# A change to a kernel

A Trainium2 kernel in raw Bass. Each change is traced through the code before it is run; then its result is given, and at the end why.

## The inputs

From the reference program:

~~~python
kernel_name = 'mk_flamingo_gated_d2_seqx_r4_119c44'
~~~

The reference program's inputs, by name, type and shape:

~~~text
x: float32 [4, 512, 256]
ctx_1024: float32 [4, 1601, 256]
g_xattn: float32 [2]
g_ffn: float32 [2]
L0_xattn_Wq_c: float32 [256, 256]
L0_xattn_bq_c: float32 [256]
L0_xattn_Wk_s: float32 [256, 256]
L0_xattn_bk_s: float32 [256]
L0_xattn_Wv_s: float32 [256, 256]
L0_xattn_bv_s: float32 [256]
L0_xattn_Wq_s: float32 [256, 256]
L0_xattn_bq_s: float32 [256]
L0_xattn_Wk_c: float32 [256, 256]
L0_xattn_bk_c: float32 [256]
L0_xattn_Wv_c: float32 [256, 256]
L0_xattn_bv_c: float32 [256]
L0_xattn_Wg: float32 [256, 512]
L0_xattn_bg: float32 [256]
L0_ffn_router_w: float32 [256, 8]
L0_ffn_up_w: float32 [8, 256, 1024]
L0_ffn_down_w: float32 [8, 1024, 256]
L1_xattn_Wq: float32 [256, 256]
L1_xattn_bq: float32 [256]
L1_xattn_Wk: float32 [256, 256]
L1_xattn_bk: float32 [256]
L1_xattn_Wv: float32 [256, 256]
L1_xattn_bv: float32 [256]
L1_xattn_Wo: float32 [256, 256]
L1_xattn_bo: float32 [256]
L1_ffn_gate_w: float32 [256, 8]
L1_ffn_gate_b: float32 [8]
L1_ffn_w1: float32 [8, 256, 1024]
L1_ffn_b1: float32 [8, 1024]
L1_ffn_w2: float32 [8, 1024, 256]
L1_ffn_b2: float32 [8, 256]
~~~

## The kernel

This version passes the check below. Parts that the changes do not touch are left out, as marked.

~~~python
from contextlib import ExitStack
import numpy as np
import concourse.bass as bass
from concourse import mybir
F32 = mybir.dt.float32
F16 = mybir.dt.float16
I32 = mybir.dt.int32
F32R = mybir.dt.float32r
ALU = mybir.AluOpType
ACT = mybir.ActivationFunctionType
AX = mybir.AxisListType
P = 128
BATCH, TOK, D = 4, 512, 256
CTX = 1601
KD = D // P
# ... lines 16 to 25 left out
E, H = 8, 1024
HT = H // P
TOP = (4, 2)
EPS = 1e-5
SCALE = 1.0 / float(np.sqrt(np.float32(D)))
BLOCK = 256
BT = BLOCK // P
NB = BATCH * TOK // BLOCK
M = NB * BT
SPARE = BATCH * TOK
ROWS = SPARE + BLOCK
ROW = D + E
STAGE = 1024
NSTAGE = 3
_COLS = [
    ("bq_c", KD), ("bv_s", KD), ("bq_s", KD), ("bk_c", KD), ("bv_c", KD), ("bg", KD),
    ("bq1", KD), ("bv1", KD), ("b1", E * HT), ("mixing", 2 * TT), ("gates", 4),
    ("lower", E * E), ("token", NT), ("spare", BT), ("gate_b", E), ("bk_s", KD), ("bk1", KD), ("router0", KD * E), ("router1", KD * E),
    ("bo", D), ("ident", P),
# ... lines 45 to 54 left out
class Queue:
    def __init__(self, sem):
        self.sem, self.steps, self.count = sem, [], 0
    def do(self, step, after=()):
        need = {}
        for sem, value in after:
            if value > need.get(sem.name, (None, 0))[1]:
                need[sem.name] = (sem, value)
        self.steps.append((step, list(need.values())))
        self.count += 1
        return (self.sem, self.count)
    def plain(self, step):
        self.steps.append(("plain", step))
    def only_if(self, register, above):
        self.steps.append(("if", register, above, self.count))
    def end_ifs(self):
        self.steps.append(("end", self.count))
    def last(self):
        return (self.sem, self.count)
# ... lines 74 to 76 left out
    def _emit(self, engine, passed, depth):
        while self.at < len(self.steps):
# ... lines 79 to 84 left out
            elif entry[0] == "if":
                _, register, above, count = entry
# ... lines 87 to 89 left out
                if end > count:
                    with engine.Else():
                        if count:
                            engine.wait_ge(self.sem, count)
                        engine.nop().then_inc(self.sem, end - count)
# ... lines 95 to 97 left out
            else:
                step, need = entry
                for sem, value in need:
                    if passed.get(sem.name, 0) < value:
                        engine.wait_ge(sem, value)
                        passed[sem.name] = value
                step(engine).then_inc(self.sem, 1)
class Loads:
    def __init__(self):
        self.steps, self.total = [], {}
    def do(self, dst, src, sem, after=()):
        self.total[sem.name] = self.total.get(sem.name, 0) + 16
        self.steps.append((dst, src, sem, list(after)))
        return (sem, self.total[sem.name])
    def emit(self, engine):
        passed = {}
        for dst, src, sem, after in self.steps:
            for s, value in after:
# ... lines 116 to 118 left out
            engine.dma_start(dst, src).then_inc(sem, 16)
# ... lines 120 to 122 left out
        self.ready, self.free = [], []
# ... lines 124 to 132 left out
class Ring:
    def __init__(self, bufs):
        self.bufs, self.n = bufs, 0
    def take(self):
        b = self.bufs[self.n % len(self.bufs)]
        self.n += 1
        return b
def build(nc, t, out):
    ctx = ExitStack()
    with ctx:
        def sem(name):
            return ctx.enter_context(nc.semaphore(name))
        pe, act, dve, pool = (Queue(sem(f"{n}_steps")) for n in ("pe", "act", "dve", "pool"))
        loads = Loads()
        engines = (pe, act, dve, pool)
        def sb(name, shape, dtype=F32, stack=ctx):
            return stack.enter_context(nc.sbuf_tensor(name, shape, dtype))
        def pair(name, shape, stack=ctx):
            hi, lo = sb(name + "_hi", shape, F32R, stack), sb(name + "_lo", shape, F32R, stack)
            whole = tuple(slice(None) for _ in shape)
# ... lines 153 to 156 left out
        b2 = sb("b2", [E, D])
        stage = sb("stage", [P, NSTAGE, STAGE])
# ... lines 159 to 161 left out
        half = sb("half_consts", [P, 3 * P + M], F16)
        before, ones, places, tiles_m = (half[:, i * P:i * P + n] for i, n in enumerate((P, P, P, M)))
# ... lines 164 to 191 left out
        norm_in, norm_out = Norm("norm_in"), Norm("norm_out")
        s_small, s_b2 = sem("small_in"), sem("b2_in")
        s_half = sem("half_in")
        s_x = [sem(f"x_in{b}") for b in range(3)]
        s_rows = [sem(f"rows_out{i}") for i in range(2)]
        s_acc = [sem(f"residual_out{i}") for i in range(2)]
        slots = Ring([Buf(stage[:, i, :]) for i in range(NSTAGE)])
        for i, s in enumerate(slots.bufs):
            s.sem = sem(f"stage{i}_in")
        def col(name, i=None, n=1):
            a, b = COL[name]
            return small[:, a:b] if i is None else small[:, a + i:a + i + n]
        ident = col("ident")
        t_small = loads.do(small[:, :], t["small"], s_small)
        rows_d = [nc.dram_tensor(f"rows{i}", (ROWS, ROW), F32, kind="Internal").ap() for i in range(2)]
        acc_d = [nc.dram_tensor("residual0", (ROWS, D), F32, kind="Internal").ap(), out]
        t_half, t_b2 = (s_half, 16), (s_b2, 16)
        def later_loads():
            loads.do(half[:, :], t["half"], s_half)
            loads.do(b2[:, :], t["b2"], s_b2)
            zeros = f32(turned.hi).rearrange("p k t -> p (k t)")[:, 0:BT * ROW].rearrange("p (t d) -> p t d", t=BT)
            t_zero = dve.do(lambda e: e.memset(zeros, 0.0))
            for i in range(2):
                for d, w, q in ((rows_d[i], ROW, s_rows[i]), (acc_d[i], D, s_acc[i])):
                    turned.free.append(loads.do(d[SPARE:ROWS, :].rearrange("(t p) d -> p t d", p=P), zeros[:, :, 0:w],
                                                q, [t_zero]))
        t_mh = pool.do(lambda e: e.memset(minus_half[:, :], -0.5))
        t_tanh = act.do(lambda e: e.activation(tanh_g[:, :], col("gates"), ACT.Tanh), [t_small])
        t_bg = dve.do(lambda e: e.tensor_scalar(half_bg[:, :], col("bg"), 0.5, None, ALU.mult), [t_small])
        t_bo = dve.do(lambda e: e.tensor_scalar(col("bo"), col("bo"), tanh_g[:, 1:2], None, ALU.mult), [t_tanh])
        t_sp = dve.do(lambda e: e.tensor_copy(small_p.hi, small[:, PAIRED[0]:PAIRED[1]]), [t_small])
        t_sp = dve.do(lambda e: e.tensor_tensor(small_p.lo, small[:, PAIRED[0]:PAIRED[1]], f32(small_p.hi),
                                                ALU.subtract), [t_sp])
        small_p.ready = [t_sp]
# ... lines 226 to 242 stand in the diff
            return mm
        def split(src, hi, lo, after, bias=None):
            if bias is None:
                a = act.do(lambda e: e.activation(hi, src, ACT.Copy), after)
                return dve.do(lambda e: e.tensor_tensor(lo, src, f32(hi), ALU.subtract), [a, *after])
            a = act.do(lambda e: e.activation(hi, src, ACT.Identity, bias=bias), after)
            return dve.do(lambda e: e.scalar_tensor_tensor(lo, src, bias, f32(hi), ALU.add, ALU.subtract), [a, *after])
        def norm_measure(nb, x, ready):
            for i in range(TT):
                v = dve.do(lambda e, i=i: e.bn_stats(nb.stats[:, i, :], x.ap[:, i, :]), [*ready, *nb.free])
            for i in range(TT):
                v = dve.do(lambda e, i=i: e.bn_aggr(nb.moments[:, i, :], nb.stats[:, i, :]), [v])
            v = dve.do(lambda e: e.tensor_scalar(nb.rstd[:, :], nb.moments[:, :, 1], EPS, None, ALU.add), [v])
            nb.ready = [pool.do(lambda e: e.tensor_tensor(nb.rstd[:, :], nb.rstd[:, :], minus_half[:, :], ALU.pow), [v, t_mh])]
        def norm_apply(nb, x):
            for i in range(TT):
                v1 = dve.do(lambda e, i=i: e.tensor_scalar(xn.ap[:, i, 0:D], x.ap[:, i, :], nb.moments[:, i, 0:1],
                                                           nb.rstd[:, i:i + 1], ALU.subtract, ALU.mult),
                            [*nb.ready, *x.ready, *xn.free])
            xn.ready, xn.free, nb.free = [v1], [], [v1]
        def norm_turn(dst, banks):
            made = []
            for k in range(KD):
                bank = banks.take()
                def turn(e, k=k, bank=bank):
                    for i in range(TT):
                        mm = e.transpose(bank.ap[:, i * P:(i + 1) * P], xn.ap[:, i, k * P:(k + 1) * P], ident)
                    return mm
                m = pe.do(turn, [*xn.ready, *bank.free])
                bank.free = [split(bank.ap, dst.hi[:, k, :], dst.lo[:, k, :], [m, *dst.free])]
                made += bank.free
            xn.free = [m]
            dst.ready, dst.free = made, []
        def barrier():
            return [q.last() for q in engines]
        class Operands:
            def __init__(self, layer, free):
                n = f"a{layer}_"
                self.layer, self.stack = layer, ExitStack()
                self.weights = pair(n + "weights", [P, t[f"aw{layer}"].shape[1]], self.stack)
                self.ctx_c = pair(n + "ctx_cols", [P, KD, CTXP], self.stack)
                self.ctx_r = pair(n + "ctx_rows", [P, CT, D], self.stack)
                for b in (self.weights, self.ctx_c, self.ctx_r):
# ... lines 286 to 308 stand in the diff
            st = ExitStack()
            two_way = layer == 0
            n = f"a{layer}_"
            gate_col = tanh_g[:, 2 * 0 + layer:2 * 0 + layer + 1]
            weights, ctx_c, ctx_r, w_ready = ops.weights, ops.ctx_c, ops.ctx_r, ops.w_ready
            xl = pair(n + "xl", [P, KD, TOK], st)
            y = None if two_way else pair(n + "y", [P, KD, TOK], st)
            s0, s1, s3, s4 = (pair(n + f"cols{i}", [P, KD, TOK], st) for i in range(4))
            s2 = turned
            probs = Ring([Buf(sb(n + f"probs{i}", [P, CTXP], F32, st)[:, :]) for i in range(2)])
            pt = Ring([pair(n + f"probs_t{i}", [P, TOK], st) for i in range(3)])
            pt_tail = pair(n + "probs_t_tail", [P, P], st)
            mixed = Ring([Buf(sb(n + f"mixed{i}", [P, D], F32, st)[:, :]) for i in range(2)])
            work = Buf(sb(n + "work", [P, KD, TOK], F32, st)[:, :, :])
            pc = Buf(sb(n + "pc", [P, TT, TOK], F32, st)[:, :, :]) if two_way else None
            xs_ = [Buf(sb(n + f"x{i}", [P, TT, D], F32, st)[:, :, :]) for i in range(2 if two_way else 3)]
            rrow = work.ap[0:1, 0, :]
            rcol = Buf(sb(n + "rcol", [P, TT], F32, st)[:, :])
            NS = 4
            cells = [[Buf(sb(n + f"cell{i}_{j}", [P, 2], F32, st)[:, :]) for j in range(NS)] for i in range(4)]
            top, nbias, sums, rinv = (Ring(c) for c in cells)
            everything = [xl, s0, s1, s3, s4, *xs_, work, rcol, *probs.bufs, *pt.bufs, pt_tail, *mixed.bufs]
            everything += [b for c in cells for b in c] + ([pc] if two_way else [y])
            for b in everything:
                b.free = list(start)
            s2.free = [*s2.free, *start]
            bank = [Buf(ps[:, i, :]) for i in range(8)]
            for b in bank:
                b.free = list(start)
            banks = Ring(bank[4:7])
            mix_bank = bank[7]
            score_banks = bank[:4]
            def wt(i, k, a=0, n=P):
                o = (i * KD + k) * D + a
                return weights.hi[:, o:o + n], weights.lo[:, o:o + n]
# ... lines 344 to 350 stand in the diff
                made = []
                for m in range(KD):
                    bk = banks.take()
                    def mms(e, m=m, bk=bk):
                        for k in range(KD):
                            mm = three(e, bk.ap, wt(w, k, m * P), (src.hi[:, k, :], src.lo[:, k, :]), k == 0, k == KD - 1)
                        return mm
                    p = pe.do(mms, [*w_ready[w // 2], *src.ready, *bk.free])
                    bk.free = [split(bk.ap, dst.hi[:, m, :], dst.lo[:, m, :], [p, *dst.free], bias and bias(m))]
                    made += bk.free
                src.free = [p]
                dst.ready, dst.free = made, []
                return p
            def query_bias(q, name):
                bk = banks.take()
                def mms(e):
                    for k in range(KD):
                        mm = three(e, bk.ap[0:1, :], pcol(name, k, 1), (q.hi[:, k, :], q.lo[:, k, :]), k == 0, k == KD - 1)
                    return mm
                p = pe.do(mms, [*small_p.ready, *q.ready, *bk.free])
                a = act.do(lambda e: e.activation(rrow, bk.ap[0:1, :], ACT.Copy), [p, *work.free])
                bk.free = [a]
                bk2 = banks.take()
                def turn(e):
                    for i in range(TT):
                        mm = e.transpose(bk2.ap[:, i:i + 1], rrow[:, i * P:(i + 1) * P], ident[0:1, 0:1])
                    return mm
                p2 = pe.do(turn, [a, *bk2.free])
                work.free = [p2]
                v = dve.do(lambda e: e.tensor_copy(rcol.ap, bk2.ap[:, 0:TT]), [p2, *rcol.free])
                bk2.free = [v]
                rcol.ready, rcol.free = [v], []
                return p
            class Tile:
# ... lines 385 to 420 left out
            groups = [list(range(a, min(a + TT, CT))) for a in range(0, CT, TT)]
            def turn_probs(o):
                o.turned = []
                for kts in groups:
# ... lines 425 to 434 left out
                    o.turned.append((kts, dst, w, dst.ready))
                o.p.free = [p]
            def mix(o):
                for kts, dst, w, ready in o.turned:
                    def mms(e, kts=kts, dst=dst, w=w):
                        for j, kt in enumerate(kts):
                            c = slice(j * P, (j + 1) * P)
                            mm = three(e, mix_bank.ap[:, 0:D], (dst.hi[0:w, c], dst.lo[0:w, c]),
# ... lines 443 to 451 left out
                a = act.do(lambda e: e.activation(o.mixed.ap, mix_bank.ap[:, 0:D], ACT.Copy, scale=o.rinv.ap[:, 0:1]),
# ... lines 453 to 469 left out
            def attend(g, dst, fill):
                tiles = []
                for i in range(TT + 2):
                    if 1 <= i <= TT:
                        turn_probs(tiles[i - 1])
                    if i < TT:
                        tiles.append(scores(i, g))
# ... lines 477 to 486 left out
            def load_x(b):
                xb = xs_[b % len(xs_)]
                src = x_d[b * TOK:(b + 1) * TOK, :].rearrange("(t p) d -> p t d", p=P)
                xb.ready, xb.free = [loads.do(xb.ap, src, s_x[b % len(xs_)], [*xb.free, *x_there])], []
# ... lines 491 to 504 left out
            fills = [[] for _ in range(SLOTS)]
            xb = load_x(0)
            to_load = []
            norm_measure(norm_in, xb, xb.ready)
            if two_way:
                ops.load_weights(0, act, dve)
                to_load = ops.context(0, act, dve)
# ... lines 512 to 517 left out
            if two_way:
                start_loads(1)
                ops.load_weights(WKC // 2, act, dve)
                fills[0] += [lambda: start_loads(2), lambda: start_loads(CTX_R - 2), later_loads]
                fills[1] += [lambda: ops.load_weights(WV // 2)]
                fills[2] += [lambda: ops.load_weights(WG // 2)]
            x_next = None
            for b in range(BATCH):
                more = b + 1 < BATCH
                def back_keys():
                    project(WKC, xl, s3, lambda m: col("bk_c", m))
                    made = []
                    for h in range(2):
                        bk = banks.take()
                        def mms(e, h=h, bk=bk):
                            for j in range(2):
                                c = slice((2 * h + j) * P, (2 * h + j + 1) * P)
                                for k in range(KD):
                                    mm = three(e, bk.ap[:, j * D:(j + 1) * D], (xl.hi[:, k, c], xl.lo[:, k, c]),
                                               wt(WVC, k, 0, D), k == 0 and j == 0, k == KD - 1)
                            return mm
                        p = pe.do(mms, [*w_ready[WVC // 2], *xl.ready, *bk.free])
                        bk.free = [split(bk.ap, s0.hi[:, h, :], s0.lo[:, h, :], [p, *s0.free])]
                        made += bk.free
                    s0.ready, s0.free, xl.free = made, [], [p]
# ... lines 543 to 548 left out
                if more:
# ... lines 550 to 552 left out
                    fills[TT - 1 if two_way else 0].append(next_x)
                    fills[TT].append(lambda: norm_measure(norm_in, x_next, x_next.ready))
                    fills[TT + 1].append(lambda: norm_apply(norm_in, x_next))
                    if not two_way:
                        to_load += ops.context(b + 1)
# ... lines 558 to 561 left out
                attend(gs[b % 2], s2, lambda i: [piece() for piece in fills[i]])
                fills = [[] for _ in range(SLOTS)]
                if more and two_way:
                    to_load += ops.context(b + 1)
                if two_way:
# ... lines 567 to 612 left out
                    def turn_pc(j):
# ... lines 614 to 621 left out
                        turned_pc.append((dst, p))
                    turn_pc(0)
                    turn_pc(1)
                    for j in range(TT):
                        dst = turned_pc[j][0]
                        def mms(e, j=j, dst=dst):
                            for m in range(KD):
                                o = (j % 2) * D + m * P
# ... lines 630 to 639 left out
                    made = []
                    for m in range(KD):
                        acc[m].free = [split(acc[m].ap, s3.hi[:, m, :], s3.lo[:, m, :], [p, *s3.free], col("bv_c", m))]
                        made += acc[m].free
                    s3.ready, s3.free = made, []
# ... lines 645 to 650 left out
                    made = []
                    gate_banks = [banks.take() for _ in range(KD)]
                    for src, f0 in ((s1, 0), (s3, KD)):
                        for m in range(KD):
                            bk = gate_banks[m]
                            def mms(e, m=m, bk=bk, src=src, f0=f0):
                                for k in range(KD):
                                    o = (WG * KD + f0 + k) * D + m * P
                                    mm = three(e, bk.ap, (weights.hi[:, o:o + P], weights.lo[:, o:o + P]),
                                               (src.hi[:, k, :], src.lo[:, k, :]), f0 + k == 0, f0 + k == 2 * KD - 1)
                                return mm
                            p = pe.do(mms, [*w_ready[WG // 2], *src.ready, *(bk.free if f0 == 0 else [])])
                            if f0:
# ... lines 664 to 667 left out
                                made.append(a)
                    t_gate = p
                    v = dve.do(lambda e: e.scalar_tensor_tensor(diff, work.ap, 1.0, diff, ALU.add, ALU.mult),
                               [*made, t_diff])
# ... lines 672 to 680 left out
                    for h in range(2):
                        bk = banks.take()
                        def turn(e, h=h, bk=bk):
                            for j in range(2):
                                c = slice((2 * h + j) * P, (2 * h + j + 1) * P)
                                for k in range(KD):
                                    o = j * D + k * P
# ... lines 688 to 698 left out
                else:
                    xl_b = xls[b % 2]
                    start_loads(1)
                    made = []
                    for m in range(KD):
# ... lines 704 to 708 left out
                        p = pe.do(mms, [*w_ready[WV // 2], *s2.ready, *bk.free])
# ... lines 710 to 715 left out
                        made.append(split(work.ap[:, m, :], y.hi[:, m, :], y.lo[:, m, :], [v, *y.free]))
                    s2.free = [p]
                    xl_b.free = [*xl_b.free, v]
                    work.free = made
                    y.ready, y.free = made, []
# ... lines 721 to 724 left out
                    def output(xb=xb):
                        for h in range(2):
                            bk = banks.take()
                            def mms(e, h=h, bk=bk):
                                for j in range(2):
                                    c = slice((2 * h + j) * P, (2 * h + j + 1) * P)
                                    for k in range(KD):
                                        mm = three(e, bk.ap[:, j * D:(j + 1) * D], (y.hi[:, k, c], y.lo[:, k, c]),
                                                   wt(WO, k, 0, D), k == 0 and j == 0, k == KD - 1)
                                return mm
                            p = pe.do(mms, [*w_ready[WO // 2], *y.ready, *bk.free])
# ... lines 736 to 744 left out
                pieces = route(layer, b, xb, banks)
# ... lines 746 to 752 left out
                if more:
                    for i in range(2):
                        fills[i].append(lambda: start_loads(1))
                    for i, piece in enumerate(pieces):
                        fills[i].append(piece)
                    xb = x_next
            if not two_way:
                pieces.pop(0)()
# ... lines 761 to 765 left out
        def route(layer, b, xb, banks):
# ... lines 767 to 769 left out
            def find_logits():
                norm_turn(turned, banks)
                bk = banks.take()
                def mms(e):
                    for k in range(KD):
                        mm = three(e, bk.ap[0:E, :], pcol(f"router{layer}", k * E, E),
# ... lines 776 to 781 left out
            def choose():
# ... lines 783 to 789 left out
                if layer == 0:
# ... lines 791 to 808 left out
                s["chosen"] = v = dve.do(lambda e: e.tensor_scalar(ch, rank[:, :, :], float(TOP[layer]), None, ALU.is_lt), [v])
# ... lines 810 to 815 left out
            def weigh():
                gate_col = tanh_g[:, 2 + layer:3 + layer]
                weights = xn.ap[:, :, D:ROW]
# ... lines 819 to 821 left out
                s["weights"] = dve.do(lambda e: e.scalar_tensor_tensor(
                    weights, logits[:, :, :], gate_col, total[:, :].unsqueeze(2).to_broadcast([P, TT, E]),
                    ALU.mult, ALU.mult), [v, t_tanh, *xn.ready])
                dst = rows_d[layer][b * TOK:(b + 1) * TOK, :].rearrange("(t p) d -> p t d", p=P)
                xn.free = [*xn.free, loads.do(dst, xn.ap, s_rows[layer], [s["weights"], *xn.ready])]
                if layer == 0:
# ... lines 828 to 853 left out
            def send_residual():
                dst = acc_d[layer][b * TOK:(b + 1) * TOK, :].rearrange("(t p) d -> p t d", p=P)
                xb.free = [loads.do(dst, xb.ap, s_acc[layer], xb.ready)]
            def turn_weights():
                bk = banks.take()
                def turn(e):
                    for i in range(TT):
                        mm = e.transpose(bk.ap[0:E, i * P:(i + 1) * P], xn.ap[:, i, D:ROW], ident)
                    return mm
                p = pe.do(turn, [s["weights"], *bk.free])
                xn.free.append(p)
                s["turned"] = act.do(lambda e: e.activation(logits_row, bk.ap[0:E, :], ACT.Copy), [p, *routed])
                bk.free = [s["turned"]]
            def add_biases():
                for h in range(2):
                    bk = banks.take()
                    def mms(e, h=h, bk=bk):
                        for j in range(2):
                            c = slice((2 * h + j) * P, (2 * h + j + 1) * P)
                            mm = e.matmul(bk.ap[:, j * D:(j + 1) * D], logits_row[:, c], b2[:, :],
# ... lines 874 to 904 left out
            def weigh_and_place():
                weigh()
                if layer == 1:
                    turn_weights()
                mark(0)
            def put_first():
                if layer == 1:
# ... lines 912 to 918 left out
            def put_rest():
                put(2)
                put(3)
            assert TT == 4
            return [find_logits, choose, weigh_and_place, put_first, put_second, put_rest]
        def finish_lists(banks):
            bk = banks.take()
            p = pe.do(lambda e: e.matmul(bk.ap[:, 0:E], ones, earlier[:, NT, :], start=True, stop=True,
                                         skip_group_check=True), [*routed, *bk.free])
            c = dve.do(lambda e: e.tensor_copy(counts_i[:, :], bk.ap[0:1, 0:E]), [p, *routed])
            bk.free = [c]
            spare = col("spare").unsqueeze(1).to_broadcast([P, E * NB, BT])
            ls = lists[:, :].rearrange("p (a t) -> p a t", t=BT)
            t_ = place3.rearrange("p (a t) -> p a t", t=BT)
            v = dve.do(lambda e: e.scalar_tensor_tensor(t_, ls, 0.0, spare, ALU.is_equal, ALU.mult), [*routed])
            v = dve.do(lambda e: e.scalar_tensor_tensor(list_i[:, :], lists[:, :], -1.0, place3, ALU.add, ALU.add), [v])
            return [v], [c]
        def experts(layer, start, pieces, bank, banks, prefetch):
            st = ExitStack()
            n = f"m{layer}_"
            gelu = (ACT.Gelu_apprx_tanh, ACT.Gelu)[layer]
            up_d, down_d = t[f"up{layer}"], t[f"down{layer}"]
            ups = [pair(n + f"up{i}", [P, KD, H], st) for i in range(2)]
            downs = [pair(n + f"down{i}", [P, HT, D], st) for i in range(2)]
            firsts, others = ([Buf(sb(n + f"{w}{i}", [P, BT, ROW], F32, st)[:, :, :]) for i in range(2)]
                              for w in ("first_block", "other_block"))
            for i in range(2):
                firsts[i].sem, others[i].sem = sem(n + f"first_in{i}"), sem(n + f"other_in{i}")
                firsts[i].count = 0
            xt = pair(n + "xt", [P, KD, BLOCK], st)
            act_out = Ring([Buf(sb(n + f"act_out{i}", [P, BLOCK], F32, st)[:, :]) for i in range(3)])
            hidden = [pair(n + f"hidden{f}", [P, BLOCK], st) for f in range(HT)]
            y = Buf(sb(n + "y", [P, BT, D], F32, st)[:, :, :])
            w_now, w_prev = (Buf(sb(n + f"w{i}", [P, BT], F32, st)[:, :]) for i in range(2))
            i_now, i_prev, i_out = (Buf(sb(n + f"i{i}", [P, BT], I32, st)[:, :]) for i in range(3))
            more_slots = [Buf(sb(n + f"stage{i}", [P, STAGE], F32, st)[:, :]) for i in range(1 if prefetch else 3)]
            for i, b in enumerate(more_slots):
                b.sem, b.free = sem(n + f"stage{i}_in"), list(start)
            own_slots, slots.bufs = slots.bufs, slots.bufs + more_slots
            def free_memory(*bufs):
# ... lines 959 to 976 stand in the diff
            list_ready, counts_ready = finish_lists(banks)
            s_add = sem(n + "added")
            rows_ready = (s_rows[layer], loads.total[s_rows[layer].name])
            acc_ready = (s_acc[layer], loads.total[s_acc[layer].name])
            start = [*start, *barrier(), rows_ready, acc_ready]
            free_memory(*firsts, *others, xt, *act_out.bufs, *hidden, y, w_now, w_prev, i_now, i_prev, i_out)
            up_banks = Ring(bank[0:5])
            x_bank, y_bank = bank[5], bank[6]
            for b in bank:
                b.free = [*b.free, *start]
            def counters(e, r):
                for key in ("adds", "others0", "others1"):
                    r[key] = e.alloc_register(n + key)
                    e.reg_mov(r[key], 0)
            pool.plain(counters)
            def others_in(i):
                def step(e):
                    e.wait_ge(others[i].sem, e.snap(pool.registers[f"others{i}"]))
                    e.wait_ge(pool.sem, before_step)
                    return e.nop()
                before_step = pool.count
                return pool.do(step)
            def gather_done(e_, j):
                g = others[j % 2] if j else firsts[e_ % 2]
                g.ready = [others_in(j % 2) if j else (g.sem, g.count)]
                return g
            def gather(e_, j):
                g = others[j % 2] if j else firsts[e_ % 2]
                rows = [list_i[:, e_ * M + j * BT + i:e_ * M + j * BT + i + 1] for i in range(BT)]
                def step(e):
                    for i in range(BT):
                        e.indirect_dma_start(out=g.ap[:, i, :], out_offset=None, in_=rows_d[layer],
                                             in_offset=bass.IndirectOffsetOnAxis(ap=rows[i], axis=0)).then_inc(g.sem, 16)
                    if j:
                        r = pool.registers[f"others{j % 2}"]
                        e.reg_add(r, r, 16 * BT)
                    e.wait_ge(pool.sem, before_step)
                    return e.nop()
                landed = []
                if j and not (e_ == 0 and j <= 2):
                    landed = [others_in(j % 2)]
                before_step = pool.count
                pool.do(step, [*list_ready, rows_ready, *landed, *g.free])
                if j == 0:
                    g.count += 16 * BT
            def add_done():
                def step(e):
                    e.wait_ge(s_add, e.snap(pool.registers["adds"]))
                    e.wait_ge(pool.sem, before_step)
# ... lines 1026 to 1028 left out
            def add():
                def step(e):
                    for i in range(BT):
                        e.indirect_dma_start(out=acc_d[layer], out_offset=bass.IndirectOffsetOnAxis(ap=i_out.ap[:, i:i + 1], axis=0),
                                             in_=y.ap[:, i, :], in_offset=None, compute_op=ALU.add).then_inc(s_add, 16)
                    e.reg_add(pool.registers["adds"], pool.registers["adds"], 16 * BT)
                    e.wait_ge(pool.sem, before_step)
                    return e.nop()
                before_step = pool.count
                pool.do(step, [acc_ready, *y.ready, *i_out.ready])
            def now_is_before():
                w_prev.ready = [dve.do(lambda e: e.tensor_copy(w_prev.ap, w_now.ap), [*w_prev.free, *w_now.ready])]
                i_prev.ready = [dve.do(lambda e: e.tensor_copy(i_prev.ap, i_now.ap), [*i_prev.free, *i_now.ready])]
            def block_in(e_, j, g):
                now_is_before()
                v = dve.do(lambda e: e.tensor_copy(w_now.ap, g.ap[:, :, D + e_]), [*w_prev.ready, *g.ready])
                w_now.ready = [v]
                o = e_ * M + j * BT
                v2 = dve.do(lambda e: e.tensor_copy(i_now.ap, list_i[:, o:o + BT]), [*i_prev.ready, *list_ready])
                i_now.ready = [v2]
# ... lines 1049 to 1056 left out
                src = x_bank.ap.rearrange("p (k t) -> p k t", k=KD)
                x_bank.free = [split(src, xt.hi, xt.lo, [p, *xt.free])]
                xt.ready = x_bank.free
            def up(e_, f):
                u, bk, a_, hb = ups[e_ % 2], up_banks.take(), act_out.take(), hidden[f]
                fs = slice(f * P, (f + 1) * P)
                dst = bk.ap[:, 0:BLOCK]
                def mms(e):
                    for k in range(KD):
                        mm = three(e, dst, (u.hi[:, k, fs], u.lo[:, k, fs]), (xt.hi[:, k, :], xt.lo[:, k, :]),
                                   k == 0, k == KD - 1)
                    return mm
                p = pe.do(mms, [*u.ready, *xt.ready, *bk.free])
                bias = {} if layer == 0 else {"bias": col("b1", e_ * HT + f)}
                a = act.do(lambda e: e.activation(a_.ap, dst, gelu, **bias), [p, *a_.free])
                bk.free = [a]
                a2 = act.do(lambda e: e.activation(hb.hi, a_.ap, ACT.Copy), [a, *hb.free])
                v = dve.do(lambda e: e.tensor_tensor(hb.lo, a_.ap, f32(hb.hi), ALU.subtract), [a2, *hb.free])
                a_.free, hb.ready, xt.free, u.free = [v], [v], [p], [p]
            def down(e_, f):
                d, hb = downs[e_ % 2], hidden[f]
                def mms(e):
                    for i in range(BT):
                        mm = three(e, y_bank.ap[:, i * D:(i + 1) * D], (hb.hi[:, i * P:(i + 1) * P], hb.lo[:, i * P:(i + 1) * P]),
                                   (d.hi[:, f, :], d.lo[:, f, :]), f == 0 and i == 0, f == HT - 1)
                    return mm
                p = pe.do(mms, [*d.ready, *hb.ready, *y_bank.free])
                hb.free = d.free = y_bank.ready = [p]
            def block_out():
                for i in range(BT):
                    a = act.do(lambda e, i=i: e.activation(y.ap[:, i, :], y_bank.ap[:, i * D:(i + 1) * D], ACT.Copy,
                                                           scale=w_prev.ap[:, i:i + 1]),
                               [*y_bank.ready, *w_prev.ready, *y.free])
                v = dve.do(lambda e: e.tensor_copy(i_out.ap, i_prev.ap), [*i_prev.ready, *y.free])
                y_bank.free, w_prev.free, i_prev.free, y.ready, i_out.ready = [a], [a], [v], [a], [v]
            y.ready = [pool.do(lambda e: e.memset(y.ap, 0.0), y.free)]
            spare = col("spare")
            for b in (i_out, i_now):
                b.ready = [dve.do(lambda e, b=b: e.tensor_scalar(b.ap, spare, -1.0, None, ALU.add), [t_small, *b.free])]
            w_now.ready = [dve.do(lambda e: e.memset(w_now.ap, 0.0), w_now.free)]
            def get_counts(e, r):
                for sem_, value in counts_ready:
                    e.wait_ge(sem_, value)
                for e_ in range(E):
                    r[e_] = e.snap(e.value_load(counts_i[0:1, e_:e_ + 1], min_val=0, max_val=BATCH * TOK))
            for q in (pe, act, dve):
                q.plain(get_counts)
            gather(0, 0)
            add()
# ... lines 1106 to 1111 stand in the diff
                    if j:
                        for q in engines:
                            q.only_if(e_, BLOCK * j)
                    g = gather_done(e_, j)
                    if j + 1 < NB and not (e_ == 0 and j <= 1):
                        gather(e_, j + 1)
                    if j == 0 and e_ + 1 < E:
# ... lines 1119 to 1140 stand in the diff
                    q.end_ifs()
            y.free = [add_done()]
            now_is_before()
            for f in range(HT):
                down(E - 1, f)
            block_out()
# ... lines 1147 to 1160 stand in the diff
        block = ctx.enter_context(nc.Block())
        @block.sync
        def _(e):
            loads.emit(e)
            e.wait_ge(*done)
        @block.tensor
        def _(e):
            pe.emit(e)
        @block.scalar
        def _(e):
            act.emit(e)
        @block.vector
        def _(e):
            dve.emit(e)
        @block.gpsimd
        def _(e):
            pool.emit(e)
def columns(w):
    a, b = w.shape
    return w.reshape(a // P, P, b).transpose(1, 0, 2).reshape(P, -1)
def kernel(**inputs):
    import concourse.bacc as _bacc
    from concourse.bass_utils import run_bass_kernel_spmd as _run
    g = {k: np.asarray(v) for k, v in inputs.items()}
    a = {}
    a["x"] = g["x"].reshape(BATCH * TOK, D)
    ctx = g["ctx_1024"]
    padded = np.concatenate([ctx, np.repeat(ctx[:, -1:], CTXP - CTX, axis=1)], axis=1)
    a["ctx_cols"] = padded.transpose(0, 2, 1).reshape(BATCH, KD, P, CTXP).transpose(0, 2, 1, 3)
    rows = np.concatenate([ctx, np.repeat(ctx[:, -1:], CT * P - CTX, axis=1)], axis=1)
    a["ctx_rows"] = rows.reshape(BATCH, CT, P, D).transpose(0, 2, 1, 3)
    one = np.float32(1)
    pos = (np.arange(TOK, dtype=np.float32) + np.float32(0.5)) * np.float32(CTX / TOK) - np.float32(0.5)
    pos = np.clip(pos, np.float32(0), np.float32(CTX - 1))
    lo = np.floor(pos).astype(np.int32)
    hi = np.minimum(lo + 1, CTX - 1)
# ... lines 1197 to 1204 left out
    a["aw1"] = np.concatenate([columns(w) for w in (
# ... lines 1206 to 1224 left out
    a["small"] = np.concatenate([parts[n] for n, _ in _COLS], axis=1)
    a["half"] = np.concatenate([np.triu(np.ones((P, P)), 1), np.ones((P, P)), np.tile(np.arange(P), (P, 1)),
# ... lines 1227 to 1229 left out
    for name, v in a.items():
        v = np.ascontiguousarray(v)
        arrays[f"in_{name}"] = v
        handles[name] = nc.dram_tensor(f"in_{name}", v.shape, mybir.dt.from_np(v.dtype), kind="ExternalInput").ap()
    out = nc.dram_tensor("out_x", (ROWS, D), F32, kind="ExternalOutput").ap()
    build(nc, handles, out)
    r = _run(nc, [arrays], core_ids=[0])
    return r.results[0]["out_x"][:BATCH * TOK].reshape(BATCH, TOK, D)
~~~

## The check

Each version is built for the chip and then run in the instruction-level simulator with its race detector on. The run must end, and the outputs must be finite and agree with the reference within bounds. A version can fail by a data race, a semaphore race, a deadlock, NaN or inf, wrong values, a read of memory that it has not written, or a refusal by the build. The simulator fills memory that was never written with NaN and refuses most reads of bytes that still belong to an earlier tile.

## Change 1, to the kernel above

~~~diff
--- before.py
+++ after.py
@@ -226,17 +226,22 @@
         def pcol(name, i, n):
             a = COL[name][0] - PAIRED[0] + i
             return small_p.hi[:, a:a + n], small_p.lo[:, a:a + n]
-        def bring(src, n, hi, lo, after, first=dve, second=pool):
+        def fetch(src, n):
             slot = slots.take()
-            landed = loads.do(slot.ap[:, :n], src, slot.sem, slot.free)
+            slot.ready = [loads.do(slot.ap[:, :n], src, slot.sem, slot.free)]
+            return slot, n
+        def convert(piece, hi, lo, after, first=dve, second=pool):
+            slot, n = piece
             view = slot.ap[:, :n]
             if len(hi.shape) == 3:
                 view = view.rearrange("p (a b) -> p a b", a=hi.shape[1])
             copy = (lambda e: e.activation(hi, view, ACT.Copy)) if first is act else (lambda e: e.tensor_copy(hi, view))
-            made = first.do(copy, [landed, *after])
+            made = first.do(copy, [*slot.ready, *after])
             made = second.do(lambda e: e.tensor_tensor(lo, view, f32(hi), ALU.subtract), [made, *after])
             slot.free = [made]
             return made
+        def bring(src, n, hi, lo, after, first=dve, second=pool):
+            return convert(fetch(src, n), hi, lo, after, first, second)
         def three(e, dst, lhs, rhs, first, last):
             for n, (a, b) in enumerate(((lhs[0], rhs[0]), (lhs[0], rhs[1]), (lhs[1], rhs[0]))):
                 mm = e.matmul(dst, a, b, start=first and n == 0, stop=last and n == 2, skip_group_check=True)
@@ -286,23 +291,31 @@
                     b.free = list(free)
                 self.w_ready = {}
                 self.first = dve if layer == 0 else act
+            def fetch_weights(self, i, first=None, second=pool):
+                a, b = i * STAGE, (i + 1) * STAGE
+                w, piece = self.weights, fetch(t[f"aw{self.layer}"][:, i * STAGE:(i + 1) * STAGE], STAGE)
+                def rest():
+                    self.w_ready[i] = [convert(piece, w.hi[:, a:b], w.lo[:, a:b], w.free, first or self.first, second)]
+                return rest
             def load_weights(self, i, first=None, second=pool):
-                a, b = i * STAGE, (i + 1) * STAGE
-                w = self.weights
-                self.w_ready[i] = [bring(t[f"aw{self.layer}"][:, a:b], STAGE, w.hi[:, a:b], w.lo[:, a:b], w.free,
-                                         first or self.first, second)]
+                self.fetch_weights(i, first, second)()
             def context(self, b, first=None, other=pool):
                 c_, r_, first = self.ctx_c, self.ctx_r, first or self.first
                 def some_cols(k, h, second):
                     half = CTXP // 2
                     c = slice(h * half, (h + 1) * half)
-                    ready = bring(t["ctx_cols"][b, :, k, c], half, c_.hi[:, k, c], c_.lo[:, k, c], c_.free, first, second)
-                    c_.ready = [*c_.ready, ready] if (k, h) != (0, 0) else [ready]
+                    piece = fetch(t["ctx_cols"][b, :, k, c], half)
+                    def rest():
+                        ready = convert(piece, c_.hi[:, k, c], c_.lo[:, k, c], c_.free, first, second)
+                        c_.ready = [*c_.ready, ready] if (k, h) != (0, 0) else [ready]
+                    return rest
                 def some_rows(a, second):
                     m = min(TT, CT - a)
-                    ready = bring(t["ctx_rows"][b, :, a:a + m, :], m * D, r_.hi[:, a:a + m, :],
-                                  r_.lo[:, a:a + m, :], r_.free, first, second)
-                    r_.ready = [*r_.ready, ready] if a else [ready]
+                    piece = fetch(t["ctx_rows"][b, :, a:a + m, :], m * D)
+                    def rest():
+                        ready = convert(piece, r_.hi[:, a:a + m, :], r_.lo[:, a:a + m, :], r_.free, first, second)
+                        r_.ready = [*r_.ready, ready] if a else [ready]
+                    return rest
                 return ([lambda k=k, h=h: some_cols(k, h, (pool, other)[h]) for k in range(KD) for h in range(2)]
                         + [lambda a=a: some_rows(a, (pool, other)[a // TT % 2]) for a in range(0, CT, TT)])
         def attention(layer, ops, start, x_d, x_there):
@@ -344,7 +357,7 @@
             def start_loads(number):
                 for _ in range(number):
                     if to_load:
-                        to_load.pop(0)()
+                        to_load.pop(0)()()
             def load_sel(b, which):
                 s4.ready = [bring(t["ctx_picked"][b, which], KD * TOK, s4.hi, s4.lo, s4.free)]
             def project(w, src, dst, bias, ready=None):
@@ -959,18 +972,22 @@
                 for b in bufs:
                     b.free = list(start)
             free_memory(*ups, *downs)
-            def load_expert(e_, piece, first=dve, second=dve):
-                u, d = ups[e_ % 2], downs[e_ % 2]
+            def fetch_expert(e_, piece):
+                h = HT // 2
                 if piece < KD:
-                    src = up_d[e_].rearrange("(k p) f -> p k f", p=P)[:, piece, :]
-                    u.ready = [bring(src, H, u.hi[:, piece, :], u.lo[:, piece, :], u.free, first)]
+                    return fetch(up_d[e_].rearrange("(k p) f -> p k f", p=P)[:, piece, :], H)
+                a = (piece - KD) * h
+                return fetch(down_d[e_].rearrange("(f p) d -> p f d", p=P)[:, a:a + h, :], h * D)
+            def convert_expert(e_, piece, fetched, first=dve, second=dve):
+                u, d, h = ups[e_ % 2], downs[e_ % 2], HT // 2
+                if piece < KD:
+                    u.ready = [convert(fetched, u.hi[:, piece, :], u.lo[:, piece, :], u.free, first, pool)]
                 else:
-                    h = HT // 2
                     a = (piece - KD) * h
-                    src = down_d[e_].rearrange("(f p) d -> p f d", p=P)[:, a:a + h, :]
-                    d.ready = [bring(src, h * D, d.hi[:, a:a + h, :], d.lo[:, a:a + h, :], d.free, first, second)]
+                    d.ready = [convert(fetched, d.hi[:, a:a + h, :], d.lo[:, a:a + h, :], d.free, first, second)]
+            quarters = [fetch_expert(0, piece) for piece in range(4)]
             for piece in range(4):
-                load_expert(0, piece, act, pool)
+                convert_expert(0, piece, quarters[piece], act, pool)
                 pieces.pop(0)()
             while pieces:
                 pieces.pop(0)()
@@ -1106,6 +1123,7 @@
             gather(0, 1)
             gather(0, 2)
             pool.plain(get_counts)
+            fetched = []
             for e_ in range(E):
                 for j in range(NB):
                     first = e_ == 0 and j == 0
@@ -1119,22 +1137,29 @@
                         gather(e_ + 1, 0)
                     y.free = [add_done()]
                     block_in(e_, j, g)
-                    ups_, downs_ = list(range(HT)), list(range(HT))
+                    downs_ = [] if first else list(range(HT))
                     before_e = e_ if j else e_ - 1
-                    if not first:
-                        for _ in range(3):
-                            down(before_e, downs_.pop(0))
-                    for _ in range(HT):
-                        f = ups_.pop(0)
+                    next_weights = j == 0 and e_ + 1 < E
+                    if next_weights:
+                        quarters = [fetch_expert(e_ + 1, piece) for piece in range(2)]
+                    for f in downs_[:3]:
+                        down(before_e, f)
+                    downs_ = downs_[3:]
+                    for f in range(HT):
                         up(e_, f)
-                        if not first and downs_:
+                        if downs_:
                             down(before_e, downs_.pop(0))
                             if not downs_:
                                 block_out()
-                        if j == 0 and e_ + 1 < E and f in (0, 2, 4, 5):
-                            load_expert(e_ + 1, (0, 2, 4, 5).index(f))
-                        if j == 0 and e_ and f >= HT - 2 and prefetch:
-                            prefetch.pop(0)()
+                        if j == 0 and f < 2 and fetched:
+                            fetched.pop(0)()
+                        if next_weights:
+                            if 0 < f <= 2:
+                                quarters.append(fetch_expert(e_ + 1, f + 1))
+                            if f in (3, 4, 5, 6):
+                                convert_expert(e_ + 1, f - 3, quarters[f - 3])
+                            if f == HT - 1:
+                                fetched = [prefetch.pop(0)() for _ in range(min(2, len(prefetch)))]
                     if not first:
                         add()
                 for q in engines:
@@ -1147,14 +1172,13 @@
             add()
             t_done = add_done()
             routed[:] = [t_done, t_done]
-            for load in prefetch:
-                load()
+            assert not prefetch
             slots.bufs = own_slots
             st.close()
             return t_done
         routed_0 = attention(0, Operands(0, []), [], t["x"], [])
         ops_1 = Operands(1, routed_0[0])
-        ahead = [lambda i=i: ops_1.load_weights(i, dve, dve) for i in range(t["aw1"].shape[1] // STAGE)]
+        ahead = [lambda i=i: ops_1.fetch_weights(i, dve, dve) for i in range(t["aw1"].shape[1] // STAGE)]
         done = experts(0, *routed_0, [*ahead, *ops_1.context(0, dve, dve)])
         routed_1 = attention(1, ops_1, barrier(), acc_d[0], [done])
         done = experts(1, *routed_1, [])
~~~

### Trace

1. The hunks, in the diff's order.
- `bring` becomes `fetch` (takes a slot, records the DMA, sets `slot.ready`) and `convert` (hi copy, lo subtract, sets `slot.free`). This touches the `stage` slots and their `stage{i}_in` semaphores.
- `Operands.fetch_weights`, `some_cols` and `some_rows` fetch at once and return `rest`, which converts. `load_weights` calls both.
- `start_loads` becomes `to_load.pop(0)()()`.
- `load_expert` becomes `fetch_expert` and `convert_expert`; expert 0 gets four fetches before its first conversion.
- `fetched = []` is added.
- In the expert loop, quarters are fetched before and during the `up` calls and converted at f = 3 to 6. Prefetches are fetched at f = 7 and converted at f = 0 and 1 of the next expert. `ups_` goes and `downs_` is sliced.
- The tail load loop becomes `assert not prefetch`; `ahead` uses `fetch_weights`.

2. Does `convert` wait for its own DMA? `fetch` stores `slot.ready = [loads.do(...)]`, and `convert` puts `*slot.ready` in the hi step's waits. The lo step waits on `made` from that hi step, so it follows the DMA transitively. If the slot were fetched again before conversion, `slot.ready` would name the wrong DMA and `slot.free` would be stale. The number of outstanding fetches is therefore the critical count.

3. Layer 0 with prefetch has `NSTAGE` + 1 = 4 slots. Call the ring positions 0, 1, 2, and so on. The initial quarters take positions 0 to 3, which are four different slots. The ring length change from 3 to 4 only shifts the starting index; every own slot was converted earlier, and the new one has `b.free = list(start)`. All four are converted before the expert loop. Outstanding after that: 0.

4. Expert 0, j = 0. Positions 4 and 5 are fetched before `up`, 6 at f = 1 and 7 at f = 2. That makes four outstanding. Conversions at f = 3, 4, 5, 6 use `quarters[0..3]`. At f = 7, prefetches take positions 8 and 9, whose slots were released by the conversions at f = 3 and 4.

5. Expert 1, j = 0. Positions 10 and 11 bring the count to four, on four different slots. At f = 0, `fetched.pop(0)()` converts 8. At f = 1 the pop converts 9, and only then is 12 fetched; 12 uses the slot of 8. At f = 2, 13 uses the slot of 9. Conversions of 10 to 13 follow at f = 3 to 6. Had the fetch at f = 1 stood above the pop, it would still use slot 8, already converted. Experts 2 to 6 repeat this pattern when two prefetches remain, and with fewer the count is smaller.

6. Expert 7 has `next_weights` false. Any entries fetched by expert 6 would still be popped, because `j == 0 and f < 2 and fetched` has no such condition. Nothing stays unconverted before `slots.bufs = own_slots`.

7. Can `assert not prefetch` fire? Seven experts (0 to 6) take up to two each, so capacity is 14. The context gives four column pieces. CTX = 1601 needs 13 row tiles of 128, giving starts 0, 4, 8, 12 and so four row pieces. That leaves six weight pieces, or twelve 512-column matrices. The list of `aw1` is left out. The printed layer 1 code names WV, WO and a query/key side, far below twelve. No printed line suggests overflow.

8. Does delayed conversion overwrite live expert weights? At expert e, `downs[(e+1)%2]` is also the buffer of e-1. `down(e-1, ...)` runs three times before the loop and once per f = 0 to 4, so all eight reads are recorded by f = 4. The down conversions are at f = 5 and 6 and carry the last `d.free`. The up buffer of e-1 had its last read before expert e began; its conversions at f = 3 and 4 carry that `u.free`.

9. Are expert weights ready before use? `u.ready` is the last pool step, and the queue's count covers both pieces. `d.ready` is the last dve step in the loop and the last pool step for expert 0. Both are recorded before the next expert's `up` and `down`, outside any `only_if`. The first trip has `downs_ = []`, so `down` and `block_out` are both skipped.

10. Could the sync queue deadlock? Every token in a DMA's waits comes from a step already recorded. Moving a fetch earlier leaves its `slot.free` pointing at still earlier steps, and the engine queues follow recording order. The initial fetches now stand ahead of the route stores, yet they wait only on earlier conversions or `start`. No cycle arises, and the fetch never sits in a conditional block.

11. Semaphore reuse: a slot's next DMA waits for its lo conversion, which follows the hi step's wait for the full previous total. Two DMAs in flight never share a slot semaphore, matching the Trainium skill's DMA page, which asks for one semaphore per in-flight slot.

12. Could the earlier initial fetches hit memory the route pieces still use, such as `xb`? The own slots live in the persistent `stage`. The additional slot has the same `start` wait as before, and a route store's completion was never in it. Sync issuing a store did not order its read before a following DMA, so the old order gave no protection either. The destination addresses and ring sequence are unchanged. No new overlap appears.

13. Closures: `rest` binds piece, a, b, k, h inside each call. `c_.ready` resets at (0, 0) and `r_.ready` at a = 0; FIFO conversion keeps these first. `w.free`, `c_.free` and `r_.free` are read at conversion. Context pieces mix pool and dve for lo, both legal on SBUF. `start_loads` makes the second call, and `load_sel` still uses the complete `bring`. Printed callers are consistent; any consumer in left-out lines cannot be checked.

14. The operands, shapes and engines of copies and subtracts are unchanged, and no SBUF is added. PSUM instructions keep their order, since the `down` and `up` sequence is three downs, then alternating pairs, as before.

15. The riskiest access is the fetch of piece 2 at f = 1 into the slot of the first prefetch, with four slots all occupied at entry. It closes on `fetched.pop(0)()` at f = 0 setting `slot.free`. The forecast is a pass, with the unseen width of `aw1` as the small remaining doubt.

Verdict before the run: it passes the check (chance of passing: 92 in 100).

### Result

The version failed with a data race.

~~~text
RaceCondition: Single-core race (core 0)
READ(a0_x1) without proper synchronization with prior op WRITE(m0_stage0) that updates m0_stage0_in to 16, but this READ only waited on m0_stage0_in >= 0. The prior op is SDMA packets on HWDGE queue of SP (qSPDynamicHW) engines 0,1,2,3,4,5,6,7,8,9,10,11,12,13,14,15 (#64 on engine 0).
Prior Instruction I-167 :  SP DMACopy wait:S[pool_steps]>=51 out=[dt.float32@m0_stage0_set:[[1024, 128], [256, 4], [1, 256]]] in=[dt.float32@in_down0_set+131072:[[256, 128], [32768, 4], [1, 256]]] queue=qSPDynamicHW mode=Copy oob_is_err=True cce_op=AluOpType.bypass single_packet=False ant_dge_precooked=True  update:S[m0_stage0_in]+=16
Current Instruction I-29484 : DVE TensorScalarPtr wait:S[rows_out0]>=64 out=[dt.float32@xn_set:[[1056, 128], [1, 256]]] in=[dt.float32@a0_x1_set:[[1024, 128], [1, 256]], dt.float32@norm_out_moments_set:[[8, 128], [1, 1]], dt.float32@norm_out_rstd_set:[[4, 128], [1, 1]]] op0=AluOpType.subtract reverse0=False op1=AluOpType.mult reverse1=False apply_transpose=False is_tensor_scalar_addr=False is_scalar_tensor_tensor=False is_tensor_tensor_scan=False negate_second_output=False  update:S[dve_steps]++1
  Fi
~~~

## Trying a fix

The write is I-167, the fetch of expert 0's piece 3 (offset 131072 = 4·128·256) into `m0_stage0`, waiting `pool_steps` ≥ 51. The read, I-29484 waiting `rows_out0` ≥ 64, is batch 3's `norm_apply` from `a0_x1`, whose bytes the extra slot reuses. That call is likely in the first `route` piece, recorded after `start`. Formerly three pieces, `weigh_and_place` included, preceded fetch 3. Its rows store made the SP queue wait for `s["weights"]`, which depends on the normalised rows. The new `quarters` line puts all four fetches ahead of that store, losing the order that step 12 discounts. A repair must put fetch 3 behind that store's wait. Fetching beside each conversion does so, and also restores layer 1's order, where three slots reuse attention memory. Loop fetches already follow every piece.

~~~diff
--- before.py
+++ after.py
@@ -986,7 +986,6 @@
                     a = (piece - KD) * h
                     d.ready = [convert(fetched, d.hi[:, a:a + h, :], d.lo[:, a:a + h, :], d.free, first, second)]
-            quarters = [fetch_expert(0, piece) for piece in range(4)]
             for piece in range(4):
-                convert_expert(0, piece, quarters[piece], act, pool)
+                convert_expert(0, piece, fetch_expert(0, piece), act, pool)
                 pieces.pop(0)()
             while pieces:
~~~

The fetch into `m0_stage0` again follows the rows store on the SP queue, so it cannot start before the weights made from `a0_x1` exist. For the initial fetches, slot order, addresses and space are those of the passing version. The early fetches inside the expert loop and the split prefetches stay. The risk is a second fault there that the first hid; four outstanding slots still count out, so a pass is likely. Chance of passing: 90 in 100.

The patched version passed the check.

The run confirms that fetching beside each conversion closes the race; it was not run on a chip. The patch cures the fault but gives up the four-ahead initial fetch. "A repair must put fetch 3 behind that store's wait" is too strong: a fetch into a slot of the persistent `stage` would also do. "three slots reuse attention memory" and the place of `norm_apply` were guesses at unprinted addresses and lines. `b.free = list(start)` remains fragile.

## Why change 1 failed

Bytes reused from an earlier buffer whose last reader is a compute engine need a wait that covers that reader, and the message reports that none did. `list(start)` did not supply it; `emit` walking the sync list in order did, through the wait for `[s["weights"], *xn.ready]`. A chip could be harmed: the Trainium skill's overview calls unsynchronized concurrent access to the same memory a real hazard, and down weights could replace x before `norm_apply` reads it (chip: not run).

The trace in hindsight. Step 12 went wrong. It asked the right question, then closed it with "Sync issuing a store did not order its read before a following DMA, so the old order gave no protection either". The store's own read was not the point; the waits in front of it were, since they held back every later entry of the sync list. The quoted sentence is also too broad: within one queue of one DMA engine, a later packet's write does come after an earlier packet's read, though nothing is ordered across engines.

Step 3 accepted `list(start)` for the new slot without asking whose memory it took, or whether `start` could cover work still in `pieces`. The printed `pieces.pop(0)()` between the old loads, and the later `start = [*start, *barrier(), rows_ready, acc_ready]` used for every buffer in the second `free_memory` call, showed that it could not be assumed. Step 10 even noted the fetches moving ahead of the route stores, but tested that only for deadlock. Step 15 therefore named the wrong riskiest access. The slot, expert-buffer and prefetch counts in steps 4, 5, 7 and 8 hold, and the patched version passes with the same `assert not prefetch`.

To carry over. When DMAs are hoisted on an in-order issuing list, list the waits of every entry they overtake, and for each destination in reused memory check that its own free list, or a wait still ahead of it on the issuing list, covers deferred engine readers of the earlier buffer.
